# A change to a kernel

A Trainium2 kernel in Tile for eight cores. Each change is traced through the code before it is run; then its result is given, and at the end why.

## The inputs

From the reference program:

~~~python
kernel_name = 'mk_vit_tower_d1_tok_img512_r4_8e197e'
~~~

The reference program's inputs, by name, type and shape, before any split over the cores:

~~~text
x: bfloat16 [128, 3, 196, 196]
L0_tok_W: bfloat16 [128, 588]
L0_tok_b: bfloat16 [128]
L0_tok_token: bfloat16 [1, 128]
L0_tok_pos: bfloat16 [197, 128]
L0_attn_q_proj: bfloat16 [8, 128, 16]
L0_attn_k_proj: bfloat16 [8, 128, 16]
L0_attn_v_proj: bfloat16 [8, 128, 16]
L0_attn_q_bias: bfloat16 [8, 16]
L0_attn_k_bias: bfloat16 [8, 16]
L0_attn_v_bias: bfloat16 [8, 16]
L0_attn_out_w: bfloat16 [128, 128]
L0_ffn_W1: bfloat16 [128, 128]
L0_ffn_b1: bfloat16 [128]
L0_ffn_W2: bfloat16 [128, 128]
L0_ffn_b2: bfloat16 [128]
~~~

## The kernel

This version passes the check below.

~~~python
import ml_dtypes
import numpy as np
import concourse.bass as bass
from concourse import mybir
from concourse.libnrt import PhysicalAddress, get_dma_mask_from_physical, logical_to_physical_core_id
BF = mybir.dt.bfloat16
F32 = mybir.dt.float32
AF = mybir.ActivationFunctionType
ALU = mybir.AluOpType
NI = 16
T = 197
NP = 196
EPS = 1e-5
GROUPS = ((0, 3), (3, 6), (6, 8))
def input_shard_spec():
    return {"x": (("core_a", "core_b", "hbm"), None, None, None)}
def _constants():
    p = np.arange(128)
    cols = {}
    cols["I"] = np.eye(128)
    cols["C"] = np.eye(128) - 1.0 / 128
    cols["tril"] = (p[:, None] >= p[None, :]).astype(np.float32)
    cols["mask8"] = (p[:, None] // 16 == np.arange(8)[None, :]).astype(np.float32)
    head = p // 16
    cols["maskP"] = ((p[:, None] >= 64) == (head[None, :] % 2 == 1)).astype(np.float32)
    row_i, row_h, row_j = p // 64, (p % 64) // 8, p % 8
    ml = np.zeros((128, 2, 128), np.float32)
    for i in range(2):
        ml[:, i, :] = (row_i[:, None] == i) & (row_h[:, None] == head[None, :]) & (row_j[:, None] >= 3)
    cols["maskL"] = ml.reshape(128, 256)
    om = np.zeros((128, 2, 32), np.float32)
    om[:, 0, :16] = 1
    om[:, 1, 16:] = 1
    cols["OM"] = om.reshape(128, 64)
    cols["ones"] = np.full((128, 1), 1.0 / 128)
    cols["me"] = (head % 2 == 0).astype(np.float32)[:, None]
    cols["mo"] = (head % 2 == 1).astype(np.float32)[:, None]
    off, n = {}, 0
    for k, v in cols.items():
        off[k] = (n, v.shape[1])
        n += v.shape[1]
    arr = np.concatenate(list(cols.values()), axis=1).astype(ml_dtypes.bfloat16)
    return arr, off
def kernel(tc, ins, outs):
    nc = tc.nc
    out = outs[0]
    x = ins["x"]
    carr, coff = _constants()
    cdram = nc.inline_tensor(carr, name="consts")
    from contextlib import ExitStack
    with ExitStack() as st:
        P1 = st.enter_context(tc.sbuf_pool(name="persist", bufs=1))
        W = st.enter_context(tc.sbuf_pool(name="work", bufs=2))
        XP = st.enter_context(tc.sbuf_pool(name="xp", bufs=8))
        EP = st.enter_context(tc.sbuf_pool(name="exps", bufs=2))
        PS = st.enter_context(tc.psum_pool(name="ps", bufs=3))
        PD = st.enter_context(tc.psum_pool(name="pd", bufs=1))
        SS = st.enter_context(tc.psum_pool(name="ss", bufs=2))
        def misc():
            return PS.tile([128, 512], F32, name="misc")
        def misc16():
            return PS.tile([128, 1024], BF, name="misc16", tag="misc")
        nc.scalar.preload_act_table_set("natural_log_exp_and_others")
        with tc.manual_schedule(engines={mybir.EngineType.Activation, mybir.EngineType.PE, mybir.EngineType.DVE, mybir.EngineType.Pool, mybir.EngineType.SP}):
            Wn = P1.tile([128, 588], BF, name="Wn")
            cst = P1.tile([128, carr.shape[1]], BF, name="cst")
            posn = P1.tile([128, 2, 128], BF, name="posn")
            rows = P1.tile([7, 128], BF, name="rows")
            wqkv = P1.tile([128, 3, 8, 16], BF, name="wqkv")
            wo = P1.tile([128, 3, 128], BF, name="wo")
            vecs = ["L0_tok_b", "L0_tok_token", "L0_attn_q_bias", "L0_attn_k_bias", "L0_attn_v_bias", "L0_ffn_b1", "L0_ffn_b2"]
            xts = [XP.tile([128, 14, 196], BF, name="xt") for _ in range(NI // 2)]
            def load_x(eng, pr, i):
                for c in range(3):
                    src = x[2 * pr + i, c].rearrange("(n p) w -> p n w", p=14)
                    eng.dma_start(out=xts[pr][64 * i + 14 * c : 64 * i + 14 * c + 14], in_=src)
            def load_row(eng, r):
                nme = vecs[r]
                src = ins[nme]
                src = src[0:1, :] if nme == "L0_tok_token" else (src[:, :].flatten().unsqueeze(0) if "bias" in nme else src[:].unsqueeze(0))
                eng.dma_start(out=rows[r : r + 1, :], in_=src)
            iden = P1.tile([128, 128], BF, name="iden")
            nc.sync.dma_start(out=iden[:], in_=cdram[:, coff["I"][0] : coff["I"][0] + 128])
            nc.scalar.dma_start(out=Wn[:], in_=ins["L0_tok_W"][:, :])
            nc.gpsimd.dma_start(out=cst[:], in_=cdram[:, :])
            load_x(nc.sync, 0, 0)
            load_x(nc.scalar, 0, 1)
            nc.scalar.dma_start(out=posn[:, 0, :], in_=ins["L0_tok_pos"][0:128, :])
            nc.scalar.dma_start(out=posn[0:69, 1, :], in_=ins["L0_tok_pos"][128:197, :])
            for r in range(7):
                load_row(nc.sync, r)
            for j, nme in enumerate(["q", "k", "v"]):
                nc.gpsimd.dma_start(out=wqkv[:, j], in_=ins[f"L0_attn_{nme}_proj"].rearrange("h d k -> d h k"))
            for j, nme in enumerate(["attn_out_w", "ffn_W1", "ffn_W2"]):
                nc.gpsimd.dma_start(out=wo[:, j], in_=ins["L0_" + nme][:, :])
            for pr in range(1, NI // 2):
                for i in range(2):
                    load_x(nc.sync, pr, i)
            def K(name):
                o, n = coff[name]
                return cst[:, o : o + n]
            I = iden[:]
            wz = P1.tile([128, 512], BF, name="wz")
            nc.vector.memset(wz[:], 0.0)
            dS = SS.tile([128, 2, 512], F32, name="dS", tag="S")
            def dummy(k, n=512, o=None):
                for _ in range(k):
                    nc.tensor.matmul((dS[:, 0] if o is None else o)[:, 0:n], lhsT=wz[:, 0:128], rhs=wz[:, 0:n], start=True, stop=True)
            dummy(11)
            Wp = P1.tile([128, 14, 2, 64], BF, name="Wp")
            nc.vector.memset(Wp[:, :, :, 42:64], 0.0)
            for i in range(2):
                nc.vector.tensor_copy(out=Wp[:, :, i, 0:42], in_=Wn[:].rearrange("h (q p) -> h p q", p=14))
            WT = P1.tile([128, 14, 128], BF, name="WT")
            for half in range(2):
                pt = misc16()
                for q in range(7):
                    src = Wp[:, half * 7 + q].rearrange("p a b -> p (a b)")
                    nc.tensor.transpose(out=pt[:, q * 128 : (q + 1) * 128], in_=src, identity=I)
                eng = nc.vector if half else nc.scalar
                (eng.tensor_copy if half else eng.copy)(out=WT[:, half * 7 : half * 7 + 7, :], in_=pt[:, 0 : 7 * 128].rearrange("p (a b) -> p a b", a=7))
            vT = P1.tile([128, 8], F32, name="vT")
            pt = misc16()
            nc.tensor.transpose(out=pt[:, 0:7], in_=rows[:], identity=I[0:7, 0:7])
            nc.vector.tensor_copy(out=vT[:, 0:7], in_=pt[:, 0:7])
            vTb = P1.tile([128, 8], BF, name="vTb")
            nc.vector.tensor_copy(out=vTb[:, 0:7], in_=pt[:, 0:7])
            tokb, tokt, qb, kb, vb, b1 = (vT[:, r : r + 1] for r in range(6))
            posb = P1.tile([128, T], F32, name="posb")
            pt = misc16()
            nc.tensor.transpose(out=pt[:, 0:128], in_=posn[:, 0, :], identity=I)
            nc.tensor.transpose(out=pt[:, 128:197], in_=posn[0:69, 1, :], identity=I[0:69, 0:69])
            nc.vector.tensor_scalar(out=posb[:, 1:T], in0=pt[:, 1:T], scalar1=tokb, scalar2=None, op0=ALU.add)
            nc.vector.tensor_scalar(out=posb[:, 0:1], in0=pt[:, 0:1], scalar1=tokt, scalar2=None, op0=ALU.add)
            h_all = P1.tile([128, NI, T], BF, name="h_all")
            nc.vector.tensor_copy(out=h_all[:, :, 0:1], in_=posb[:, 0:1].unsqueeze(1).broadcast_to([128, NI, 1]))
            mk = P1.tile([128, 4], F32, name="mk")
            nc.vector.tensor_copy(out=mk[:, 0:1], in_=K("me"))
            nc.vector.tensor_copy(out=mk[:, 1:2], in_=K("mo"))
            nc.vector.tensor_scalar(out=mk[:, 2:4], in0=mk[:, 0:2], scalar1=kb, scalar2=None, op0=ALU.mult)
            WoT = P1.tile([128, 128], BF, name="WoT")
            CWoT = P1.tile([128, 128], BF, name="CWoT")
            W1T = P1.tile([128, 128], BF, name="W1T")
            W2T = P1.tile([128, 128], BF, name="W2T")
            cc2 = P1.tile([128, 1], F32, name="cc2")
            orow = P1.tile([99, 128], F32, name="orow")
            def setup2():
                woP = P1.tile([128, 8, 16], BF, name="woP")
                nc.vector.tensor_copy(out=woP[:], in_=wo[:, 0].rearrange("n (k h) -> n h k", h=8))
                woP2 = woP[:].rearrange("n h k -> n (h k)")
                wm = P1.tile([128, 2, 128], BF, name="wm")
                nc.vector.tensor_tensor(out=wm[:], in0=wo[:, 1:3], in1=K("tril").unsqueeze(1).broadcast_to([128, 2, 128]), op=ALU.mult)
                pt = misc16()
                nc.tensor.transpose(out=pt[:, 0:128], in_=woP2, identity=I)
                nc.tensor.transpose(out=pt[:, 128:256], in_=wm[:, 0], identity=I)
                nc.tensor.transpose(out=pt[:, 256:384], in_=wm[:, 1], identity=I)
                nc.vector.tensor_copy(out=WoT[:], in_=pt[:, 0:128])
                nc.vector.tensor_copy(out=W1T[:], in_=pt[:, 128:256])
                nc.vector.tensor_copy(out=W2T[:], in_=pt[:, 256:384])
                pf = misc()
                nc.tensor.matmul(pf[:, 0:128], lhsT=woP2, rhs=K("C"), start=True, stop=True)
                nc.vector.tensor_copy(out=CWoT[:], in_=pf[:, 0:128])
                pf = misc()
                nc.tensor.matmul(pf[:, 128:129], lhsT=CWoT[:], rhs=vTb[:, 4:5], start=True, stop=True)
                nc.tensor.matmul(pf[0:99, 0:128], lhsT=vTb[:, 4:5].broadcast_to([128, 99]), rhs=WoT[:], start=True, stop=False)
                nc.tensor.matmul(pf[0:99, 0:128], lhsT=vTb[:, 6:7].broadcast_to([128, 99]), rhs=I, start=False, stop=True)
                nc.vector.tensor_copy(out=cc2[:], in_=pf[:, 128:129])
                nc.vector.tensor_copy(out=orow[:], in_=pf[0:99, 0:128])
            VMs = [P1.tile([128, 2, 8, 32], BF, name=f"VM{g}") for g in range(2)]
            for v in VMs:
                nc.vector.memset(v[:], 0.0)
            epst = P1.tile([128, 1], F32, name="epst")
            nc.vector.memset(epst[:], EPS)
            recv = [P1.tile([99, 7, (b - a) * 512], BF, name=f"recv{g}") for g, (a, b) in enumerate(GROUPS)]
            mine = [P1.tile([99, (b - a) * 512], BF, name=f"mine{g}") for g, (a, b) in enumerate(GROUPS)]
            OM = K("OM").rearrange("p (e c) -> p e c", e=2)
            maskL = K("maskL").rearrange("p (i c) -> p i c", i=2)
            wq, wk, wv = (wqkv[:, j].rearrange("p h k -> p (h k)") for j in range(3))
            def v2(ps):
                return ps[:, 0 : 2 * T].rearrange("p (i t) -> p i t", i=2)
            def flat(t):
                return t[:].rearrange("p i t -> p (i t)")
            NPR = NI // 2
            D = [dict() for _ in range(NPR)]
            def ok(*prs):
                return all(0 <= p < NPR for p in prs)
            def embed(n):
                s = D[n]
                s["h"] = h = h_all[:, 2 * n : 2 * n + 2, :]
                pe = [misc(), misc()]
                for q in range(14):
                    for i in range(2):
                        b0 = 64 * i
                        nc.tensor.matmul(
                            pe[i][:, 0:NP],
                            lhsT=WT[b0 : b0 + 42, q, :],
                            rhs=xts[n][b0 : b0 + 42, :, q : 196 : 14],
                            start=q == 0,
                            stop=q == 13,
                        )
                for i in range(2):
                    nc.vector.tensor_tensor(out=h[:, i, 1:T], in0=pe[i][:, 0:NP], in1=posb[:, 1:T], op=ALU.add)
            def center(n, fast=False):
                s = D[n]
                ph = misc()
                nc.tensor.matmul(ph[:, 0 : 2 * T], lhsT=K("C"), rhs=s["h"].rearrange("p i t -> p (i t)"), start=True, stop=True)
                s["hc"] = hc = W.tile([128, 2, T], BF, name="hc", bufs=5)
                if fast:
                    s["sq1"] = sq = W.tile([128, 2, T], BF, name="sq1")
                    nc.scalar.activation(out=sq[:], in_=v2(ph), func=AF.Square)
                nc.vector.tensor_copy(out=hc[:], in_=v2(ph))
                if not fast:
                    square(n, "hc", "1")
            def square(n, key, tag):
                s = D[n]
                s["sq" + tag] = sq = W.tile([128, 2, T], BF, name="sq" + tag)
                nc.gpsimd.tensor_tensor(out=sq[:], in0=s[key][:], in1=s[key][:], op=ALU.mult)
            def var(n, tag):
                s = D[n]
                sq = s["sq" + tag]
                s["rep" + tag] = rep = misc()
                pvv = rep[:, 400:404]
                for c in range(4):
                    o = 98 * (c % 2)
                    nc.tensor.matmul(pvv[0:99, c : c + 1], lhsT=sq[:, c // 2, o : o + 99], rhs=K("ones"), start=True, stop=True)
            def rstd(n, tag):
                s = D[n]
                rep = s["rep" + tag]
                ln = W.tile([99, 4], F32, name="ln" + tag)
                nc.scalar.activation(out=ln[:], in_=rep[0:99, 400:404], func=AF.Ln, bias=epst[0:99], scale=1.0)
                s["rs" + tag] = rs = W.tile([99, 4], BF, name="rs" + tag)
                nc.scalar.activation(out=rs[:], in_=ln[:], func=AF.Exp, scale=-0.5)
            def norm(n, tag, src, dst, bufs):
                s = D[n]
                rep, rs = s["rep" + tag], s["rs" + tag]
                for c in range(4):
                    o = (c // 2) * T + 98 * (c % 2)
                    nc.tensor.matmul(rep[:, o : o + 99], lhsT=rs[:, c : c + 1].broadcast_to([99, 128]), rhs=I[0:99, 0:99], start=True, stop=True)
                s[dst] = hn = W.tile([128, 2, T], BF, name=dst, bufs=bufs)
                nc.vector.tensor_tensor(out=hn[:], in0=s[src][:], in1=v2(rep), op=ALU.mult)
            def norm1(n):
                norm(n, "1", "hc", "hn", 2)
                s = D[n]
                s["hD"] = hD = W.tile([128, 2, 2, 64], BF, name="hD")
                s["hL"] = hL = W.tile([128, 2, 8, 8], BF, name="hL")
                hn = s["hn"]
                for i in range(2):
                    nc.gpsimd.tensor_copy(out=hD[:, i], in_=hn[:, i, 128:192].unsqueeze(1).broadcast_to([128, 2, 64]))
                for i in range(2):
                    nc.gpsimd.tensor_copy(out=hL[:, i], in_=hn[:, i, 189:197].unsqueeze(1).broadcast_to([128, 8, 8]))
            def qk_mm(n):
                s = D[n]
                s["pq"], s["pk"] = misc(), misc()
                nc.tensor.matmul(s["pq"][:, 0 : 2 * T], lhsT=wq, rhs=flat(s["hn"]), start=True, stop=True)
                nc.tensor.matmul(s["pk"][:, 0 : 2 * T], lhsT=wk, rhs=flat(s["hn"]), start=True, stop=True)
            def q_evac(n):
                s = D[n]
                s["Q"] = Q = W.tile([128, 2, T], BF, name="Q")
                nc.scalar.activation(out=Q[:], in_=v2(s["pq"]), func=AF.Identity, bias=qb, scale=1.0)
            def k_evac(n, fast=False):
                s = D[n]
                pk = s["pk"]
                s["KM"] = KM = W.tile([128, 2, 2, T], BF, name="KM")
                if fast:
                    nc.scalar.activation(out=KM[:, 1], in_=v2(pk), func=AF.Identity, bias=mk[:, 3:4], scale=mk[:, 1:2])
                for e in range(1 if fast else 2):
                    nc.vector.tensor_scalar(out=KM[:, e], in0=v2(pk), scalar1=mk[:, e : e + 1], scalar2=mk[:, 2 + e : 3 + e], op0=ALU.mult, op1=ALU.add)
                s["KP"] = KP = W.tile([128, 2, 2, 64], BF, name="KP")
                for e in range(2):
                    nc.gpsimd.tensor_copy(out=KP[:, :, e], in_=KM[:, e, :, 128:192])
                KL0 = W.tile([128, 2, 8], BF, name="KL0")
                nc.gpsimd.tensor_tensor(out=KL0[:], in0=KM[:, 0, :, 189:197], in1=KM[:, 1, :, 189:197], op=ALU.add)
                s["KL"] = KL = W.tile([128, 2, 8, 8], BF, name="KL")
                for i in range(2):
                    nc.gpsimd.tensor_tensor(
                        out=KL[:, i],
                        in0=KL0[:, i].unsqueeze(1).broadcast_to([128, 8, 8]),
                        in1=K("mask8").unsqueeze(2).broadcast_to([128, 8, 8]),
                        op=ALU.mult,
                    )
            def v_all(n):
                s = D[n]
                hn, hL, hD = s["hn"], s["hL"], s["hD"]
                pv = misc()
                for i in range(2):
                    nc.tensor.matmul(pv[:, 128 * i : 128 * i + 128], lhsT=hn[:, i, 0:128], rhs=wv, start=True, stop=True)
                nc.tensor.matmul(pv[:, 256:384], lhsT=hL[:].rearrange("p i h j -> p (i h j)"), rhs=wv, start=True, stop=True)
                s["VM"] = VM = VMs[n % 2]
                for i in range(2):
                    for e in range(2):
                        nc.vector.tensor_copy(
                            out=VM[:, i, e::2, 16 * e : 16 * e + 16],
                            in_=pv[:, 128 * i : 128 * i + 128].rearrange("p (g e d) -> p g e d", g=4, e=2)[:, :, e, :],
                        )
                s["VL"] = VL = W.tile([128, 2, 128], BF, name="VL")
                nc.vector.tensor_tensor(out=VL[:], in0=pv[:, 256:384].unsqueeze(1).broadcast_to([128, 2, 128]), in1=maskL, op=ALU.mult)
                s["pvp"] = pv = misc()
                for i in range(2):
                    nc.tensor.matmul(pv[:, 128 * i : 128 * i + 128], lhsT=hD[:, i].rearrange("p e t -> p (e t)"), rhs=wv, start=True, stop=True)
                s["VP"] = VP = W.tile([128, 2, 128], BF, name="VP")
                nc.vector.tensor_tensor(
                    out=VP[:],
                    in0=pv[:, 0:256].rearrange("p (i c) -> p i c", i=2),
                    in1=K("maskP").unsqueeze(1).broadcast_to([128, 2, 128]),
                    op=ALU.mult,
                )
            def left_mm(n):
                s = D[n]
                pv = s["pvp"]
                for i in range(2):
                    for u in range(2):
                        nc.tensor.matmul(
                            pv[64 * i + 32 * u : 64 * i + 32 * u + 32, 256 : 256 + T],
                            lhsT=s["KL"][:, i, 4 * u : 4 * u + 4].rearrange("p h j -> p (h j)"),
                            rhs=s["Q"][:, i],
                            start=True,
                            stop=True,
                        )
            def left_exp(n):
                s = D[n]
                s["Pl"] = Pl = EP.tile([128, T], BF, name="Pl")
                nc.scalar.activation(out=Pl[:], in_=s["pvp"][:, 256 : 256 + T], func=AF.Exp, scale=0.25)
            def scores(n, m):
                s = D[n]
                Q, KM, KP = s["Q"], s["KM"], s["KP"]
                if m == 0:
                    s["Pp"] = EP.tile([128, 4, 2, T], BF, name="Pp")
                    s["Pm"] = EP.tile([128, 2, 8, T], BF, name="Pm")
                    s["a"] = W.tile([128, 2, T], BF, name="a", bufs=5)
                S = [SS.tile([128, 2, 512], F32, name="S") for _ in range(2)]
                for u in range(2):
                    for g in range(4):
                        r = slice(32 * g, 32 * g + 32)
                        if m == 0:
                            lt, rh = KP[r, u].rearrange("p e t -> p (e t)"), Q[r, u]
                        else:
                            lt, rh = KM[r, u, m - 1, 0:128], Q[r, m - 1]
                        nc.tensor.matmul(S[g // 2][:, g % 2, T * u : T * u + T], lhsT=lt, rhs=rh, start=True, stop=True)
                s["S"] = S
            def pv_mm(n, i):
                s = D[n]
                s["pd"] = pd = PD.tile([128, 512], F32, name="pd")
                for which in (1, 0):
                    for step in range(4):
                        for g in range(4):
                            r = slice(32 * g, 32 * g + 32)
                            oo = pd[r, T * which : T * which + T]
                            if step == 0:
                                lt, rh = (s["VL"][:, i, r] if which == 0 else maskL[:, i, r]), s["Pl"][:]
                            elif step == 1:
                                lt, rh = (s["VP"][:, i, r] if which == 0 else K("maskP")[:, 0:32]), s["Pp"][:, g, i]
                            else:
                                e = step - 2
                                lt, rh = (s["VM"][:, i, 2 * g + e] if which == 0 else OM[:, e]), s["Pm"][:, i, 2 * g + e]
                            nc.tensor.matmul(oo, lhsT=lt, rhs=rh, start=step == 0, stop=step == 3)
            def pv_norm(n, i):
                s = D[n]
                pd = s["pd"]
                lnd = W.tile([128, T], F32, name="lnd")
                nc.scalar.activation(out=lnd[:], in_=pd[:, T : 2 * T], func=AF.Ln)
                rden = W.tile([128, T], F32, name="rden")
                nc.scalar.activation(out=rden[:], in_=lnd[:], func=AF.Exp, scale=-1.0)
                nc.vector.tensor_tensor(out=s["a"][:, i], in0=pd[:, 0:T], in1=rden[:], op=ALU.mult)
            def proj(n):
                s = D[n]
                p2 = misc()
                nc.tensor.matmul(p2[:, 0 : 2 * T], lhsT=CWoT[:], rhs=flat(s["a"]), start=True, stop=True)
                s["hc2"] = hc2 = W.tile([128, 2, T], BF, name="hc2")
                nc.vector.scalar_tensor_tensor(out=hc2[:], in0=v2(p2), scalar=cc2[:], in1=s["hc"][:], op0=ALU.add, op1=ALU.add)
                square(n, "hc2", "2")
            def ffn(n, g):
                s = D[n]
                pf = misc()
                nc.tensor.matmul(pf[:, 0 : 2 * T], lhsT=W1T[:], rhs=flat(s["hn2"]), start=True, stop=True)
                gl = W.tile([128, 2, T], BF, name="gl")
                nc.scalar.activation(out=gl[:], in_=v2(pf), func=AF.Gelu, bias=b1, scale=1.0)
                s["gl"] = gl
            def ffn_out(n, g):
                s = D[n]
                gl = s["gl"]
                po = misc()
                for i in range(2):
                    for par in range(2):
                        k = 99 - par
                        oo = po[0:k, (2 * i + par) * 128 : (2 * i + par) * 128 + 128]
                        sl = slice(par, T, 2)
                        nc.tensor.matmul(oo, lhsT=s["h"][:, i, sl], rhs=I, start=True, stop=False)
                        nc.tensor.matmul(oo, lhsT=s["a"][:, i, sl], rhs=WoT[:], start=False, stop=False)
                        nc.tensor.matmul(oo, lhsT=gl[:, i, sl], rhs=W2T[:], start=False, stop=True)
                off = (n - GROUPS[g][0]) * 512
                mv = mine[g][:, off : off + 512].rearrange("p (i r c) -> p i r c", i=2, r=2)
                pov = po[:].rearrange("p (i r c) -> p i r c", i=2, r=2)
                for par in range(2):
                    k = 99 - par
                    nc.vector.tensor_tensor(
                        out=mv[0:k, :, par], in0=pov[0:k, :, par], in1=orow[0:k].unsqueeze(1).broadcast_to([k, 2, 128]), op=ALU.add
                    )
            def ffn_batch(g):
                a, b = GROUPS[g]
                for q in range(a, b + 1):
                    if q < b:
                        ffn(q, g)
                    if q > a:
                        ffn_out(q - 1, g)
                preload()
            def preload():
                nc.scalar.preload_act_table_set("natural_log_exp_and_others")
            def exps(n, m, gp):
                if not ok(n):
                    return
                s = D[n]
                if m == 0:
                    o = s["Pp"][:, 2 * gp : 2 * gp + 2].rearrange("p g i t -> p g (i t)")
                else:
                    o = s["Pm"][:, m - 1, 4 * gp : 4 * gp + 4].rearrange("p (g e) t -> p g (e t)", e=2)
                nc.scalar.activation(out=o, in_=s["S"][gp][:, :, 0 : 2 * T], func=AF.Exp, scale=0.25)
            ends = {b + 1: g for g, (a, b) in enumerate(GROUPS)}
            def send(cc, g):
                a, b = GROUPS[g]
                for arm in tc.SwitchCoreId([mybir.EngineType.Pool, mybir.EngineType.SP], n=256):
                    r = arm.logical % 8
                    dst = logical_to_physical_core_id(arm.logical - r, arm.node_id_4, trn_type="TRN2")
                    if r == 0:
                        if g == 0:
                            cc.wait_entry_barrier(synchronizes=[recv[g][:]])
                        store(g, 0, mine[g][:])
                        a, b = GROUPS[g]
                        ev = mine[g][98:99].rearrange("p (i f) -> p i f", f=256)[:, :, 0:128]
                        nc.sync.dma_start(out=out[2 * a : 2 * b, 196:197, :].rearrange("i u c -> u i c"), in_=ev)
                        inc = 0
                        for q in range(1, 8):
                            src = logical_to_physical_core_id(arm.logical - r + q, arm.node_id_4, trn_type="TRN2")
                            inc += bin(get_dma_mask_from_physical(src, dst)).count("1")
                        cc.wait_inc(cc.sems[g], inc, acquire=[recv[g][:]])
                        for q in range(1, 8):
                            store(g, q, recv[g][:, q - 1])
                        ev = recv[g][98:99].rearrange("p r (i f) -> p r i f", f=256)[:, :, :, 0:128]
                        od = out[16:128].rearrange("(r i) t c -> t r i c", i=16)[196:197, :, 2 * a : 2 * b, :]
                        nc.sync.dma_start(out=od, in_=ev)
                    else:
                        pa = PhysicalAddress.from_phys(dst, node_id=arm.node_id_4)
                        assert pa.rid == arm.pa.rid
                        cc.remote_dma(
                            recv[g][:, r - 1],
                            mine[g][:],
                            remote_sem=cc.sems[g],
                            pid=pa.pnc,
                            routing_id=pa.rid,
                            dma_engine_mask=get_dma_mask_from_physical(arm.pa.phys, dst),
                        )
            def store(g, r, src):
                a, b = GROUPS[g]
                ev = src.rearrange("p (i f) -> p i f", f=256)
                i0, i1 = 16 * r + 2 * a, 16 * r + 2 * b
                nc.sync.dma_start(out=out[i0:i1, 0:196, :].rearrange("i (p u) c -> p i (u c)", u=2), in_=ev[0:98])
            preload()
            cc = st.enter_context(tc.collective(replica_groups=[list(range(8))], shared_outs=[r[:] for r in recv], sems=len(GROUPS)))
            embed(0)
            center(0, fast=True)
            dummy(2)
            embed(1)
            var(0, "1")
            rstd(0, "1")
            dummy(2)
            norm1(0)
            dummy(2)
            qk_mm(0)
            k_evac(0, fast=True)
            q_evac(0)
            center(1)
            dummy(2)
            v_all(0)
            left_mm(0)
            left_exp(0)
            for n in range(0, NPR + 2):
                if ok(n):
                    scores(n, 0)
                exps(n, 0, 0)
                if ok(n + 1):
                    var(n + 1, "1")
                if ok(n - 1):
                    pv_mm(n - 1, 1)
                if ok(n + 1):
                    rstd(n + 1, "1")
                exps(n, 0, 1)
                if ok(n - 1):
                    pv_norm(n - 1, 1)
                if ok(n - 2):
                    norm(n - 2, "2", "hc2", "hn2", 5)
                if n == 0:
                    setup2()
                    for m in mine:
                        nc.gpsimd.memset(m[96:99, :], 0.0)
                if n in ends:
                    ffn_batch(ends[n])
                if ok(n):
                    scores(n, 1)
                exps(n, 1, 0)
                exps(n, 1, 1)
                if ok(n + 1):
                    norm1(n + 1)
                if ok(n + 2):
                    embed(n + 2)
                if ok(n - 1):
                    proj(n - 1)
                if ok(n + 1):
                    qk_mm(n + 1)
                    k_evac(n + 1)
                    q_evac(n + 1)
                if ok(n):
                    scores(n, 2)
                exps(n, 2, 0)
                if ok(n + 2):
                    center(n + 2)
                if ok(n + 1):
                    v_all(n + 1)
                exps(n, 2, 1)
                if ok(n):
                    pv_mm(n, 0)
                if ok(n + 1):
                    left_mm(n + 1)
                if ok(n - 1):
                    var(n - 1, "2")
                if ok(n):
                    pv_norm(n, 0)
                if ok(n + 1):
                    left_exp(n + 1)
                if ok(n - 1):
                    rstd(n - 1, "2")
                if n in ends:
                    send(cc, ends[n])
~~~

## The check

Each version is built for the chip and then run in the instruction-level simulator with its race detector on. The run must end, and the outputs must be finite and agree with the reference within bounds. A version can fail by a data race, a semaphore race, a deadlock, NaN or inf, wrong values, a read of memory that it has not written, or a refusal by the build. The simulator fills memory that was never written with NaN and refuses most reads of bytes that still belong to an earlier tile. Tile gives a tile its slot at its first write; tiles of one tag take their slots in the order in which the code first writes them, while other ready work may be reordered; a deadlock over slots is found when the kernel is built. The race detector takes semaphore waits and drains, with what follows from them, as order. Queue order serves between TensorE's matmuls and transposes, except in the row-tile case below; on another engine it does not order a compute instruction's write after an earlier compute instruction's read, whatever the distance. It also counts as data races, when nothing orders them, two engines on one PSUM bank and 32-partition quadrant, reads included; two matmuls from different row tiles of one tiling mode into one bank and quadrant; and two Pool instructions in which different Q7 cores both read or both write the same 16 partitions, the cores being counted from each operand's start partition. A wait on an engine's compute instruction covers its earlier compute instructions. Most reads of SBUF or PSUM bytes last written under another tensor's name are refused, padding included.

## Change 1, to the kernel above

~~~diff
--- before.py
+++ after.py
@@ -88,7 +88,7 @@
             nc.scalar.dma_start(out=posn[:, 0, :], in_=ins["L0_tok_pos"][0:128, :])
             nc.scalar.dma_start(out=posn[0:69, 1, :], in_=ins["L0_tok_pos"][128:197, :])
             for r in range(7):
-                load_row(nc.sync, r)
+                load_row(nc.scalar if r % 2 else nc.sync, r)
             for j, nme in enumerate(["q", "k", "v"]):
                 nc.gpsimd.dma_start(out=wqkv[:, j], in_=ins[f"L0_attn_{nme}_proj"].rearrange("h d k -> d h k"))
             for j, nme in enumerate(["attn_out_w", "ffn_W1", "ffn_W2"]):
@@ -184,11 +184,13 @@
             D = [dict() for _ in range(NPR)]
             def ok(*prs):
                 return all(0 <= p < NPR for p in prs)
-            def embed(n):
-                s = D[n]
-                s["h"] = h = h_all[:, 2 * n : 2 * n + 2, :]
-                pe = [misc(), misc()]
-                for q in range(14):
+            def embed(n, half):
+                s = D[n]
+                if half == 0:
+                    s["h"] = h_all[:, 2 * n : 2 * n + 2, :]
+                    s["pe"] = [misc(), misc()]
+                pe, h = s["pe"], s["h"]
+                for q in range(7 * half, 7 * half + 7):
                     for i in range(2):
                         b0 = 64 * i
                         nc.tensor.matmul(
@@ -198,7 +200,7 @@
                             start=q == 0,
                             stop=q == 13,
                         )
-                for i in range(2):
+                for i in range(2 if half else 0):
                     nc.vector.tensor_tensor(out=h[:, i, 1:T], in0=pe[i][:, 0:NP], in1=posb[:, 1:T], op=ALU.add)
             def center(n, fast=False):
                 s = D[n]
@@ -455,10 +457,12 @@
                 nc.sync.dma_start(out=out[i0:i1, 0:196, :].rearrange("i (p u) c -> p i (u c)", u=2), in_=ev[0:98])
             preload()
             cc = st.enter_context(tc.collective(replica_groups=[list(range(8))], shared_outs=[r[:] for r in recv], sems=len(GROUPS)))
-            embed(0)
+            embed(0, 0)
+            embed(0, 1)
             center(0, fast=True)
             dummy(2)
-            embed(1)
+            embed(1, 0)
+            embed(1, 1)
             var(0, "1")
             rstd(0, "1")
             dummy(2)
@@ -476,23 +480,24 @@
                 if ok(n):
                     scores(n, 0)
                 exps(n, 0, 0)
+                exps(n, 0, 1)
                 if ok(n + 1):
                     var(n + 1, "1")
+                    rstd(n + 1, "1")
                 if ok(n - 1):
                     pv_mm(n - 1, 1)
-                if ok(n + 1):
-                    rstd(n + 1, "1")
-                exps(n, 0, 1)
+                if ok(n - 2):
+                    norm(n - 2, "2", "hc2", "hn2", 5)
                 if ok(n - 1):
                     pv_norm(n - 1, 1)
-                if ok(n - 2):
-                    norm(n - 2, "2", "hc2", "hn2", 5)
                 if n == 0:
                     setup2()
                     for m in mine:
                         nc.gpsimd.memset(m[96:99, :], 0.0)
                 if n in ends:
                     ffn_batch(ends[n])
+                if ok(n + 2):
+                    embed(n + 2, 0)
                 if ok(n):
                     scores(n, 1)
                 exps(n, 1, 0)
@@ -500,24 +505,23 @@
                 if ok(n + 1):
                     norm1(n + 1)
                 if ok(n + 2):
-                    embed(n + 2)
-                if ok(n - 1):
-                    proj(n - 1)
+                    embed(n + 2, 1)
                 if ok(n + 1):
                     qk_mm(n + 1)
                     k_evac(n + 1)
                     q_evac(n + 1)
+                if ok(n - 1):
+                    proj(n - 1)
                 if ok(n):
                     scores(n, 2)
                 exps(n, 2, 0)
+                exps(n, 2, 1)
+                if ok(n):
+                    pv_mm(n, 0)
                 if ok(n + 2):
                     center(n + 2)
                 if ok(n + 1):
                     v_all(n + 1)
-                exps(n, 2, 1)
-                if ok(n):
-                    pv_mm(n, 0)
-                if ok(n + 1):
                     left_mm(n + 1)
                 if ok(n - 1):
                     var(n - 1, "2")
~~~

### Trace

1. Diff in order:
- `load_row` alternates queues: odd r (1, 3, 5) on `nc.scalar`, even r on `nc.sync`. Touches `rows`.
- `embed(n, half)`: `s["h"]` and two "misc" PSUM tiles made at half 0; q runs 0..6, then 7..13; the adds into `h_all` run only at half 1.
- Prologue: `embed(0,·)` and `embed(1,·)` called as adjacent halves.
- Loop top: `exps(n,0,1)` and `rstd(n+1)` earlier, `norm(n-2,"2")` before `pv_norm(n-1,1)`; `embed(n+2,0)` after `ffn_batch`, before `scores(n,1)`. Tags "misc", "S", "pd", `rs1`, `hn2`.
- Loop bottom: `embed(n+2,1)` after `norm1`; `proj(n-1)` after `qk_mm/k_evac/q_evac`; `exps(n,2,1)` and `pv_mm(n,0)` ahead of `center(n+2)`; `left_mm` joins the `v_all` guard.

2. Rows. Does the ACT queue accept these loads? They are plain copies into SBUF; ACT issues HWDGE just as SP does, and no cast is added relative to the SP form. Seven disjoint partitions of `rows` are written; the reader is `nc.tensor.transpose(out=pt[:, 0:7], in_=rows[:], ...)`, which depends on all seven writes. DMA completion order across queues is free, but the reader depends on each write, whichever queue issued it. Legal and ordered.

3. Embed arithmetic. With half=0, q is 0..6, `start=q == 0` fires once per `pe[i]`; with half=1, q is 7..13, `stop=q == 13` fires once. The 14 terms are complete. `pe, h = s["pe"], s["h"]` finds both entries, since half 0 always runs first: prologue for n=0,1; in trip n for n+2 under the same guard `ok(n + 2)`. Trip 0 makes pair 2, trip 5 makes pair 7, trip 6 makes none. `range(2 if half else 0)` leaves no read of a partial sum at half 0.

4. Can something clear the open group? Between the halves PE issues `scores(n,1)` and `norm1(n+1)`. On the Trainium skill's PSUM page, a `first_mm` matmul clears the has_written bits of its whole 2 KiB bank over the quadrants it writes. So the danger is another `start=True` in the same bank. `scores` writes S tiles of pool `ss`, each 4096 bytes per partition, two banks; `norm1` writes `rep1`, its own misc tile. Each misc tile is `[128, 512]` F32 = 2048 bytes, exactly one bank. While `pe0`, `pe1` are live no other tile shares their banks, so bits set at q=0..6 are still set at q=7. The count is 3 + 1 + 4 = 8 banks, unchanged.

5. Does holding two misc tiles longer exhaust the three slots? Middle trip n=3, in write order:
- End of trip 2: `ph(4)`, `pv(3)`, `pvp(3)`, `rep2(1)`. `left_exp(3)` frees `pvp(3)`.
- Trip 3: `var(4)` writes `rep1(4)`. Live: `rep2(1)`, `rep1(4)`, perhaps `pvp(3)` until its ACT read, which is queued earlier.
- `norm(1,"2")` reads `rep2(1)`: freed. Live: `rep1(4)`.
- `embed(5,0)`: `pe0`, `pe1`. Live: exactly 3.
- `scores(3,1)` takes no misc. `norm1(4)` writes into the existing `rep1(4)`, and its DVE multiply frees it.
- `embed(5,1)` frees both pe by the two DVE adds.
- `pq`, `pk`, then `p2`, each with earlier-queued evacuations behind it.
The peak is 3 and no first write falls between `embed(·,0)` and `norm1`.

6. The fuller trips. n=4 runs `ffn_batch(0)`: with `rep1(5)` held, two slots serve `pf`, `pf`, `po`; the first `pf` is freed by its Gelu before `po` needs a place. This is before `embed(6,0)`, whose two tiles take the slots left by the last `po` tiles after the DVE adds into `mine`. n=0: `setup2` uses `pt`, `pf`, `pf` one after another around `rep1(1)`, then `embed(2,0)` takes two. n=7 and n=9 have no embed. Prologue: `embed(0,0)`, `embed(0,1)` back to back equal the old call; `ph(0)` plus two pe of pair 1 is three. No first write waits on something queued behind it.

7. Reordered PE and ACT work at the top. S: `scores(n,1)` needs both S tiles freed by `exps(n,0,0)` and `exps(n,0,1)`, both earlier on ACT. `rstd(n+1)` reads `rep1` columns 400:404 just written by `var`; `sq1` came from `center(n+1)` in trip n-1 (prologue for pair 1). `pv_mm(n-1,1)` needs the one pd slot, freed by `pv_norm(n-1,0)` at the end of trip n-1. `norm(n-2)` uses `rs2` from `rstd(n-2,"2")` in trip n-1, and its DVE multiply now precedes that of `pv_norm`; neither depends on the other.

8. Is `hn2` ready before `ffn_batch`? At n=4, `norm(2)` precedes `ffn_batch(0)`; at n=9, `norm(7)` precedes the last. `a(2)` half 1 was written in trip 3. The order holds.

9. Bottom. `pv_mm(n,0)` reads `Pp`, `Pl`, `VL`, `VP`, `VM` of pair n, made in trip n-1 or earlier in trip n, and `Pm[:, 0]` from `exps(n,1,·)`. Its pd slot was freed by `pv_norm(n-1,1)`. Running before `v_all(n+1)` is harmless: that writes `VMs[(n+1)%2]`, the other buffer, whose reader `pv_mm(n-1,1)` is earlier; Tile tracks that write-after-read. `scores(n,2)` still follows `exps(n,1,1)`.

10. `proj(n-1)` after `qk_mm`: `p2` needs a slot beside `pq`, `pk`: three. It reads `hc(n-1)`; `hc` has 5 buffers and `center(n+2)` writes later, so pairs n-1..n+2 are four. `hc2` has 2; `hc2(n-3)` was read by `norm(n-3)` in trip n-1. `square` on Pool just follows the `k_evac` copies; all these start at partition 0, so each core keeps its own 16 partitions.

11. `left_mm(n+1)` straight after `v_all(n+1)`: `pvp` columns 256:453 share a bank with columns 0:256 that DVE reads for `VP`. Engine collision in one bank? The Tile bank tracker serializes any same-bank pair of two engines within a tensor, so the matmul waits for the DVE read. `KL` and `Q` of n+1 come earlier in the trip. Column groups differ, the row tile does not.

12. Row tiles. Could `pe[0]` (partitions 0..41) and `pe[1]` (64..105) collide in a bank? They are different misc tiles, hence different banks. A reused bank (`dS`'s apart) passes through a DVE or ACT read and release before its next first matmul, which separates old and new row tiles. `scores` puts g=0..3 in four different banks. Clean.

13. Activation tables: Gelu stays inside `ffn_batch`, followed by `preload()`; the moved Ln and Exp calls lie on the natural-log-exp side. `send` and its semaphores are untouched.

14. The riskiest access is the half-finished accumulation in `pe` held across `scores` and `norm1`, with slots at exactly three. It closes by `s["pe"] = [misc(), misc()]` giving whole banks and by `norm(n - 2, ...)` now sitting ahead of `embed(n + 2, 0)`. No fault was found; the forecast is that the version passes.

Verdict before the run: it passes the check (chance of passing: 91 in 100).

### Result

The version passed the check.

## Why change 1 passed

A near version deadlocked:

~~~text
concourse.bass_interp.DeadlockException: Deadlock detected!
Tile misc_1393 (needed by I-1394, InstMatmult from kernel.py::376) is waiting for a slot of tag 'misc' (without tag= or offset=, a tile's tag is its name) of pool 'ps' (bufs=3); all of that tag's slots are held by misc_1324, misc_1377, misc_1378.
If the tiles on a line above must be live at the same time, raise bufs= for their tag or give some of them another tag.
Core 0, ins I-1396, InstActivation from kernel.py::378 deadlocked waiting for instruction I-1394, InstMatmult from kernel.py::376 to complete in instruction I-1396
[cut]
~~~

From that version to this one:

~~~diff
--- before.py
+++ after.py
@@ -495,8 +495,8 @@
                     for m in mine:
                         nc.gpsimd.memset(m[96:99, :], 0.0)
+                if n in ends:
+                    ffn_batch(ends[n])
                 if ok(n + 2):
                     embed(n + 2, 0)
-                if n in ends:
-                    ffn_batch(ends[n])
                 if ok(n):
                     scores(n, 1)
~~~

The fragile place is the count of "misc" slots while `embed(n + 2, 0)` holds two of the three through its half-finished accumulation. `var(n + 1, "1")` has already taken the third for `rep1`, which only `norm1(n + 1)` frees. So nothing between `embed(n + 2, 0)` and `norm1(n + 1)` may take a new "misc" tile. In the passing version only `scores(n, 1)` and its `exps` lie there, and they use tag "S". `ffn_batch` runs before the embed half, while two slots are free for its `pf` and `po`.

The near version puts `embed(n + 2, 0)` ahead of `ffn_batch(ends[n])`. `ends` has keys 4, 7 and 9, and `ok(n + 2)` holds only at 4, so trip 4 is where both run. There `rep1(5)` and the two `pe` tiles of pair 6 fill all three slots. Likely these are misc_1324, misc_1377 and misc_1378, and misc_1393 is the first `pf`, whose matmul I-1394 the Gelu I-1396 awaits. Their releases, `norm1(5)` and `embed(6, 1)`, come later in the code, behind the waiting matmul.

The rule is the code's `bufs=3`, with slots taken in code order as the check states and `tc.manual_schedule` holding each listed engine, PE among them, to the order written; the message confirms that all three slots were held. The accumulation itself survives because each `pe` tile is a whole 2 KiB bank.

On a chip. No chip run of this version is shown, and a pass in the simulator leaves that open.

The trace in hindsight. The forecast was right. Steps 5 and 6 decided it: step 5 finds the peak of three and no first write of "misc" between the embed half and `norm1`; step 6 places `ffn_batch(0)` "before `embed(6,0)`", with `rep1(5)` held and two slots left. The near version breaks exactly that order. Step 14 names whole banks and the earlier `norm(n - 2, ...)` as the closing lines and leaves out the `ffn_batch` placement, although step 6 had it. The pass settles the slot doubts of steps 5, 6 and 10 in the build. For trips 7 and 9 the swap changes nothing, since no embed runs there.

To carry over. When a PSUM accumulation is split so that its tiles stay open across other calls, list every first write of the same tag between the halves, in the rare trips with an extra batch too, and count the slots still held by tiles whose release comes later.
